# Ordering of the normalised-row stores to expert_d against the reuse of the shared SBUF area by the scan, on four engines

A Trainium2 kernel in raw Bass, reviewed for correctness before it was run.

## The reference

~~~python
import numpy as np
import jax
import jax.numpy as jnp
def _softmax(x, axis=-1):
    return jax.nn.softmax(x, axis=axis)
def _gelu(x):
    return jax.nn.gelu(x, approximate=True)
def _silu(x):
    return jax.nn.silu(x)
def _sigmoid(x):
    return jax.nn.sigmoid(x)
def _layernorm(x, axis=-1, eps=1e-05):
    m = jnp.mean(x, axis=axis, keepdims=True)
    v = jnp.var(x, axis=axis, keepdims=True)
    return (x - m) / jnp.sqrt(v + eps)
def _scatter_add(tgt, idx, src, axis=0):
    return tgt.at[idx].add(src)
def _segment_sum(src, seg, n):
    return jax.ops.segment_sum(src, seg, n)
kernel_name = 'mk_prb_d1_jaxref_r4_d49618'
def setup_inputs(seed: int=0):
    np.random.seed(seed)
    _w = jnp.asarray
    def _L0_attn_setup():
        import jax, jax.numpy as jnp
        import numpy as np
        D_MODEL, D_STATE, D_CONV = (256, 16, 4)
        BATCH, SEQ = (4, 512)
        LN_EPS = 1e-05
        def _causal_depthwise_conv(x_btd, conv_w, conv_b):
            x_bdt = jnp.transpose(x_btd, (0, 2, 1))
            y = jax.lax.conv_general_dilated(x_bdt, conv_w, window_strides=(1,), padding=[(D_CONV - 1, 0)], dimension_numbers=('NCH', 'OIH', 'NCH'), feature_group_count=D_MODEL)
            y = y + conv_b[None, :, None]
            return jnp.transpose(y, (0, 2, 1))
        def _mamba_forward(x, W_in, b_in, conv_w, conv_b, W_bc, b_bc, W_dt, b_dt, A_log, D, W_out, b_out, ln_g, ln_b):
            B_, T, _ = x.shape
            proj = x @ W_in + b_in
            x_ssm, x_gate = jnp.split(proj, 2, axis=-1)
            x_conv = jax.nn.silu(_causal_depthwise_conv(x_ssm, conv_w, conv_b))
            BC = x_conv @ W_bc + b_bc
            Bm, Cm = jnp.split(BC, 2, axis=-1)
            dt = jax.nn.softplus(x_conv @ W_dt + b_dt)
            A = -jnp.exp(A_log)
            def step(h, inp):
                xt, dtt, Bt, Ct = inp
                dA = jnp.exp(dtt[:, :, None] * A)
                h = h * dA + (dtt * xt)[:, :, None] * Bt[:, None, :]
                y = jnp.einsum('bdn,bn->bd', h, Ct) + xt * D
                return (h, y)
            h0 = jnp.zeros((B_, D_MODEL, D_STATE), x.dtype)
            xs = (jnp.swapaxes(x_conv, 0, 1), jnp.swapaxes(dt, 0, 1), jnp.swapaxes(Bm, 0, 1), jnp.swapaxes(Cm, 0, 1))
            _, ys = jax.lax.scan(step, h0, xs)
            y = jnp.swapaxes(ys, 0, 1)
            y = y * jax.nn.silu(x_gate)
            out = y @ W_out + b_out
            res = out + x
            mu = jnp.mean(res, axis=-1, keepdims=True)
            var = jnp.var(res, axis=-1, keepdims=True)
            return (res - mu) * jax.lax.rsqrt(var + LN_EPS) * ln_g + ln_b
        key = jax.random.key(seed)
        ks = jax.random.split(key, 16)
        s_in = 1.0 / np.sqrt(D_MODEL)
        inp = {'x': jax.random.normal(ks[0], (BATCH, SEQ, D_MODEL), dtype=jnp.float32), 'W_in': jax.random.normal(ks[1], (D_MODEL, 2 * D_MODEL), dtype=jnp.float32) * s_in, 'b_in': jnp.zeros((2 * D_MODEL,), jnp.float32), 'conv_w': jax.random.normal(ks[2], (D_MODEL, 1, D_CONV), dtype=jnp.float32) * 0.5, 'conv_b': jnp.zeros((D_MODEL,), jnp.float32), 'W_bc': jax.random.normal(ks[3], (D_MODEL, 2 * D_STATE), dtype=jnp.float32) * s_in, 'b_bc': jnp.zeros((2 * D_STATE,), jnp.float32), 'W_dt': jax.random.normal(ks[4], (D_MODEL, D_MODEL), dtype=jnp.float32) * s_in, 'b_dt': jnp.zeros((D_MODEL,), jnp.float32), 'A_log': jax.random.normal(ks[5], (D_MODEL, D_STATE), dtype=jnp.float32), 'D': jnp.ones((D_MODEL,), jnp.float32), 'W_out': jax.random.normal(ks[6], (D_MODEL, D_MODEL), dtype=jnp.float32) * s_in, 'b_out': jnp.zeros((D_MODEL,), jnp.float32), 'ln_g': jnp.ones((D_MODEL,), jnp.float32), 'ln_b': jnp.zeros((D_MODEL,), jnp.float32)}
        return inp
    _L0_attn_in = _L0_attn_setup()
    def _L0_ffn_setup():
        import jax, jax.numpy as jnp
        import numpy as np
        DIM = 256
        E = 8
        K = 2
        EPS = 1e-05
        def _ln(x, g, b):
            mu = jnp.mean(x, axis=-1, keepdims=True)
            var = jnp.mean(jnp.square(x - mu), axis=-1, keepdims=True)
            return (x - mu) * jax.lax.rsqrt(var + EPS) * g + b
        key = jax.random.key(seed)
        ks = jax.random.split(key, 8)
        H = 2 * DIM
        s_in = 1.0 / np.sqrt(DIM)
        s_h = 1.0 / np.sqrt(H)
        return {'x': jax.random.normal(ks[0], (2, 512, DIM), dtype=jnp.float32), 'gate_w': jax.random.uniform(ks[1], (DIM, E), minval=-s_in, maxval=s_in, dtype=jnp.float32), 'w1': jax.random.uniform(ks[2], (E, DIM, H), minval=-s_in, maxval=s_in, dtype=jnp.float32), 'b1': jax.random.uniform(ks[3], (E, H), minval=-s_in, maxval=s_in, dtype=jnp.float32), 'ln1_g': jnp.ones((E, H), dtype=jnp.float32), 'ln1_b': jnp.zeros((E, H), dtype=jnp.float32), 'w2': jax.random.uniform(ks[4], (E, H, DIM), minval=-s_h, maxval=s_h, dtype=jnp.float32), 'b2': jax.random.uniform(ks[5], (E, DIM), minval=-s_h, maxval=s_h, dtype=jnp.float32), 'ln_g': jnp.ones((DIM,), dtype=jnp.float32), 'ln_b': jnp.zeros((DIM,), dtype=jnp.float32)}
    _L0_ffn_in = _L0_ffn_setup()
    _d = {'L0_attn_x': _L0_attn_in['x'], 'L0_attn_W_in': _L0_attn_in['W_in'], 'L0_attn_b_in': _L0_attn_in['b_in'], 'L0_attn_conv_w': _L0_attn_in['conv_w'], 'L0_attn_conv_b': _L0_attn_in['conv_b'], 'L0_attn_W_bc': _L0_attn_in['W_bc'], 'L0_attn_b_bc': _L0_attn_in['b_bc'], 'L0_attn_W_dt': _L0_attn_in['W_dt'], 'L0_attn_b_dt': _L0_attn_in['b_dt'], 'L0_attn_A_log': _L0_attn_in['A_log'], 'L0_attn_D': _L0_attn_in['D'], 'L0_attn_W_out': _L0_attn_in['W_out'], 'L0_attn_b_out': _L0_attn_in['b_out'], 'L0_attn_ln_g': _L0_attn_in['ln_g'], 'L0_attn_ln_b': _L0_attn_in['ln_b'], 'L0_ffn_gate_w': _L0_ffn_in['gate_w'], 'L0_ffn_w1': _L0_ffn_in['w1'], 'L0_ffn_b1': _L0_ffn_in['b1'], 'L0_ffn_ln1_g': _L0_ffn_in['ln1_g'], 'L0_ffn_ln1_b': _L0_ffn_in['ln1_b'], 'L0_ffn_w2': _L0_ffn_in['w2'], 'L0_ffn_b2': _L0_ffn_in['b2'], 'L0_ffn_ln_g': _L0_ffn_in['ln_g'], 'L0_ffn_ln_b': _L0_ffn_in['ln_b']}
    _x0 = _d['L0_attn_x']
    _d['L0_attn_x'] = jax.random.normal(jax.random.fold_in(jax.random.key(seed), 1), (8, 1024, 256), dtype=_x0.dtype)
    del _x0
    return _d
def reference(L0_attn_x, L0_attn_W_in, L0_attn_b_in, L0_attn_conv_w, L0_attn_conv_b, L0_attn_W_bc, L0_attn_b_bc, L0_attn_W_dt, L0_attn_b_dt, L0_attn_A_log, L0_attn_D, L0_attn_W_out, L0_attn_b_out, L0_attn_ln_g, L0_attn_ln_b, L0_ffn_gate_w, L0_ffn_w1, L0_ffn_b1, L0_ffn_ln1_g, L0_ffn_ln1_b, L0_ffn_w2, L0_ffn_b2, L0_ffn_ln_g, L0_ffn_ln_b):
    def _L0_attn_ref(x, W_in, b_in, conv_w, conv_b, W_bc, b_bc, W_dt, b_dt, A_log, D, W_out, b_out, ln_g, ln_b):
        import jax, jax.numpy as jnp
        import numpy as np
        D_MODEL, D_STATE, D_CONV = (256, 16, 4)
        BATCH, SEQ = (4, 512)
        LN_EPS = 1e-05
        def _causal_depthwise_conv(x_btd, conv_w, conv_b):
            x_bdt = jnp.transpose(x_btd, (0, 2, 1))
            y = jax.lax.conv_general_dilated(x_bdt, conv_w, window_strides=(1,), padding=[(D_CONV - 1, 0)], dimension_numbers=('NCH', 'OIH', 'NCH'), feature_group_count=D_MODEL)
            y = y + conv_b[None, :, None]
            return jnp.transpose(y, (0, 2, 1))
        def _mamba_forward(x, W_in, b_in, conv_w, conv_b, W_bc, b_bc, W_dt, b_dt, A_log, D, W_out, b_out, ln_g, ln_b):
            B_, T, _ = x.shape
            proj = x @ W_in + b_in
            x_ssm, x_gate = jnp.split(proj, 2, axis=-1)
            x_conv = jax.nn.silu(_causal_depthwise_conv(x_ssm, conv_w, conv_b))
            BC = x_conv @ W_bc + b_bc
            Bm, Cm = jnp.split(BC, 2, axis=-1)
            dt = jax.nn.softplus(x_conv @ W_dt + b_dt)
            A = -jnp.exp(A_log)
            def step(h, inp):
                xt, dtt, Bt, Ct = inp
                dA = jnp.exp(dtt[:, :, None] * A)
                h = h * dA + (dtt * xt)[:, :, None] * Bt[:, None, :]
                y = jnp.einsum('bdn,bn->bd', h, Ct) + xt * D
                return (h, y)
            h0 = jnp.zeros((B_, D_MODEL, D_STATE), x.dtype)
            xs = (jnp.swapaxes(x_conv, 0, 1), jnp.swapaxes(dt, 0, 1), jnp.swapaxes(Bm, 0, 1), jnp.swapaxes(Cm, 0, 1))
            _, ys = jax.lax.scan(step, h0, xs)
            y = jnp.swapaxes(ys, 0, 1)
            y = y * jax.nn.silu(x_gate)
            out = y @ W_out + b_out
            res = out + x
            mu = jnp.mean(res, axis=-1, keepdims=True)
            var = jnp.var(res, axis=-1, keepdims=True)
            return (res - mu) * jax.lax.rsqrt(var + LN_EPS) * ln_g + ln_b
        return _mamba_forward(x, W_in, b_in, conv_w, conv_b, W_bc, b_bc, W_dt, b_dt, A_log, D, W_out, b_out, ln_g, ln_b)
    def _L0_ffn_ref(x, gate_w, w1, b1, ln1_g, ln1_b, w2, b2, ln_g, ln_b):
        import jax, jax.numpy as jnp
        import numpy as np
        DIM = 256
        E = 8
        K = 2
        EPS = 1e-05
        def _ln(x, g, b):
            mu = jnp.mean(x, axis=-1, keepdims=True)
            var = jnp.mean(jnp.square(x - mu), axis=-1, keepdims=True)
            return (x - mu) * jax.lax.rsqrt(var + EPS) * g + b
        shape = x.shape
        xf = x.reshape(-1, shape[-1])
        gates = jax.nn.softmax(xf @ gate_w, axis=-1)
        topw, topi = jax.lax.top_k(gates, K)
        topw = topw / jnp.sum(topw, axis=-1, keepdims=True)
        combine = jnp.sum(topw[:, :, None] * jax.nn.one_hot(topi, E, dtype=xf.dtype), axis=1)
        h = jnp.einsum('td,edh->teh', xf, w1) + b1
        h = _ln(h, ln1_g, ln1_b)
        h = jax.nn.gelu(h, approximate=False)
        y = jnp.einsum('teh,ehd->ted', h, w2) + b2
        out = jnp.einsum('ted,te->td', y, combine)
        out = _ln(out + xf, ln_g, ln_b)
        return out.reshape(shape)
    x = L0_attn_x
    xn = _layernorm(x, axis=-1)
    x = x + _L0_attn_ref(xn, L0_attn_W_in, L0_attn_b_in, L0_attn_conv_w, L0_attn_conv_b, L0_attn_W_bc, L0_attn_b_bc, L0_attn_W_dt, L0_attn_b_dt, L0_attn_A_log, L0_attn_D, L0_attn_W_out, L0_attn_b_out, L0_attn_ln_g, L0_attn_ln_b) + _L0_ffn_ref(xn, L0_ffn_gate_w, L0_ffn_w1, L0_ffn_b1, L0_ffn_ln1_g, L0_ffn_ln1_b, L0_ffn_w2, L0_ffn_b2, L0_ffn_ln_g, L0_ffn_ln_b)
    return x
_drawn_inputs = setup_inputs
def setup_inputs(seed=0):
    import zlib
    import numpy as np
    out = dict(_drawn_inputs(seed))
    spreads = {'L0_attn_b_in': (0.0, 0.1),
     'L0_attn_conv_b': (0.0, 0.1),
     'L0_attn_b_bc': (0.0, 0.1),
     'L0_attn_b_dt': (0.0, 0.8),
     'L0_attn_D': (1.0, 0.6),
     'L0_attn_b_out': (0.0, 0.299),
     'L0_attn_ln_g': (1.0, 0.2),
     'L0_attn_ln_b': (0.0, 0.1),
     'L0_ffn_ln1_g': (1.0, 0.6),
     'L0_ffn_ln1_b': (0.0, 0.8),
     'L0_ffn_ln_g': (1.0, 0.2),
     'L0_ffn_ln_b': (0.0, 0.1)}
    factors = {'L0_ffn_b1': 8.0, 'L0_ffn_b2': 8.0}
    for name, (base, spread) in spreads.items():
        noise = np.random.default_rng([zlib.crc32(name.encode()), seed]).standard_normal(out[name].shape)
        drawn = base * np.exp(spread * noise) if base else spread * noise
        out[name] = jnp.asarray(drawn.astype(out[name].dtype))
    for name, factor in factors.items():
        out[name] = (out[name] * factor).astype(out[name].dtype)
    return out
~~~

## The kernel before

This version failed with a data race:

~~~text
RaceCondition: Single-core race (core 0)
WRITE(area) without proper synchronization with prior op READ(area) that updates xn_stored to 128, but this WRITE only waited on xn_stored >= 112. The prior op is SDMA packets on HWDGE queue of Activation (qActDynamicHW) engines 0,1,2,3,4,5,6,7,8,9,10,11,12,13,14,15 (#54 on engine 0).
Prior Instruction I-2395 : ACT DMACopy out=[dt.float32@expert_d_set:R[Activation_tmp_2393][[256, 128], [32768, 8], [1, 256]], R64[Activation_bcreg1_lo:Activation_bcreg1_hi]] in=[dt.float32@area_set:R[Activation_tmp_2383][[17408, 128], [272, 8], [1, 256]], R64[Activation_bcreg1_lo:Activation_bcreg1_hi]] queue=qActDynamicHW mode=Copy oob_is_err=True cce_op=AluOpType.bypass single_packet=False ant_dge_precooked=True  update:S[xn_stored]+=16
Current Instruction I-1697 :  PL Memset out=[dt.float32@area_set+13324:[[17408, 128], [513, 4], [1, 512]]] mode=Const constant=0  update:S[gate_zero]++1
~~~

Parts that the change does not touch are left out, as marked.

~~~python
import numpy as np
import concourse.bass as bass
from concourse import mybir
from contextlib import ExitStack, contextmanager
ALU = mybir.AluOpType
ACT = mybir.ActivationFunctionType
AX = mybir.AxisListType
F32 = mybir.dt.float32
BF16 = mybir.dt.bfloat16
I32 = mybir.dt.int32
BATCH, SEQ, DIM, STATE, TAPS = 8, 1024, 256, 16, 4
EXPERTS, HIDDEN = 8, 512
P = 128
EPS = 1e-5
KD = DIM // P
KH = HIDDEN // P
TOKENS = BATCH * SEQ
ROW = DIM + 16
TOK = EXPERTS
RING = 8
TILES = TOKENS // P
CHUNK = 512
TPC = CHUNK // P
CHUNKS = TOKENS // CHUNK
PAIRS = STATE // 2
SORTED = 2 * TILES + EXPERTS
LAG = 2
AHEAD = 2
REGION = TILES + 1
FFN_TURNS = SORTED
MAMBA_TURNS = CHUNKS * PAIRS
LOADED = FFN_TURNS + 2
IDLE_BLOCKS = LOADED - 2 * TILES
BLOCKS = EXPERTS * REGION + IDLE_BLOCKS
GROUP = 8
TURNS = TILES // GROUP
PARTS = 3
BC = 2 * STATE
TASKS = [None, "gate0", None, "dt0", "dt1", None, "gate1", None]
BC_TURN = 2
CONV_TURN = 2
GATE_TURN = 6
DT_TAKEN = TASKS.index("dt1") + 1
END_BUFS = 4
CONSTS = 22 + 5
# ... lines 46 to 60 left out
def build_program(nc, x, W_in, b_in, conv_w, conv_b, W_bc, b_bc, W_dt, b_dt, A_log, D_skip, W_out, b_out,
# ... lines 62 to 64 left out
    xnT_d = nc.dram_tensor("xnT_d", [CHUNKS + 2, P, KD * CHUNK], F32).ap()
    ssm_d = nc.dram_tensor("ssm_d", [CHUNKS + 2, P, KD * CHUNK], F32).ap()
    sorted_x = nc.dram_tensor("sorted_x", [BLOCKS * P, ROW], F32).ap()
    expert_d = nc.dram_tensor("expert_d", [TOKENS + P, DIM], F32).ap()
    mamba_d = nc.dram_tensor("mamba_d", [TOKENS + CHUNK, DIM], F32).ap()
    B_rows_d = nc.dram_tensor("B_rows_d", [CHUNKS + 1, STATE, CHUNK], F32).ap()
    b1_parts_d = nc.dram_tensor("b1_parts_d", [PARTS, EXPERTS * HIDDEN], BF16).ap()
    b2_parts_d = nc.dram_tensor("b2_parts_d", [PARTS, EXPERTS * DIM], BF16).ap()
    ctx = ExitStack()
    with ctx:
        def sb(name, shape, dt=F32):
            return ctx.enter_context(nc.sbuf_tensor(name, shape, dt))
        def pb(name, shape):
            return ctx.enter_context(nc.psum_tensor(name, shape, F32))
        def sem(name):
            return ctx.enter_context(nc.semaphore(name))
# ... lines 81 to 104 left out
        eps_col = sb("eps_col", [P, 1])
        half_neg = sb("half_neg", [P, 1])
        mean_var = sb("mean_var", [P, TILES, 2])
        rstd = sb("rstd", [P, TILES])
        b_out_rep = sb("b_out_rep", [P, DIM])
        place = sb("place", [P, TILES, 2], I32)
        pad_row = sb("pad_row", [1, EXPERTS], I32)
        row_of = sb("row_of", [1, LOADED], I32)
        expert_of = sb("expert_of", [1, LOADED + AHEAD], I32)
        class Carve:
            def __init__(self, tensor, size):
                self.tensor, self.size, self.at = tensor, size, 0
            def take(self, *shape):
                n = int(np.prod(shape))
                v = self.tensor[:, self.at:self.at + n]
                self.at += n
                assert self.at <= self.size, (self.at, self.size)
                if len(shape) == 2:
                    return v.rearrange("p (a b) -> p a b", a=shape[0])
                if len(shape) == 3:
                    return v.rearrange("p (a b c) -> p a b c", a=shape[0], b=shape[1])
                return v
        area = sb("area", [P, TILES * ROW])
        row_all = area[:, :].rearrange("p (n d) -> p n d", d=ROW)
        row_tok = area[:, :].bitcast(I32).rearrange("p (n d) -> p n d", d=ROW)[:, :, DIM + TOK]
        xn_all = row_all[:, :, 0:DIM]
        scan_area = Carve(area, TILES * ROW)
        xT_in = scan_area.take(KD, CHUNK)
        x_conv = scan_area.take(KD, CHUNK)
        dtx = scan_area.take(KD, CHUNK)
        gate_silu = [scan_area.take(KD, CHUNK)]
        dt_sb = [scan_area.take(KD, CHUNK)]
        FIRST = -(-scan_area.at // ROW)
        gate_silu.append(scan_area.take(KD, CHUNK))
        dt_sb.append(scan_area.take(KD, CHUNK))
        JOIN = KD * CHUNK + 1
        decay_row, inflow_row, h_row = (scan_area.take(n, JOIN + 1) for n in (2, 2, 4))
        decay, inflow, h_sb = (v.rearrange("p b (k t) -> p b k t", k=KD)[:, :, :, 0:CHUNK] for v in (decay_row, inflow_row, h_row))
        scan_more = Carve(sb("more", [P, 7300]), 7300)
        B_rep = [scan_more.take(2, CHUNK) for _ in range(2)]
        xpad = scan_more.take(KD, TAPS - 1 + CHUNK)
        mid = scan_more.take(KD, CHUNK)
        gated = scan_more.take(KD, CHUNK)
        bc_f = scan_more.take(CHUNK)[0:PARTS * BC, :]
        bc_rest = scan_more.take(CHUNK)[0:PARTS * BC, :]
        bc_parts = [scan_more.take(CHUNK // 2)[0:PARTS * BC, :].bitcast(BF16) for _ in range(2)]
        bc_mid = scan_more.take(CHUNK // 2)[0:PARTS * BC, :].bitcast(BF16)
        mo_stage = sb("mo_stage", [P, KD * CHUNK])
        y_sb = mo_stage[:, :].rearrange("p (q d) -> p q d", d=DIM)
        end_area = Carve(area, TILES * ROW)
        ex, emo, er1, exb, en0, en1, eo = ([end_area.take(2, DIM) for _ in range(END_BUFS)] for _ in range(7))
        more_again = Carve(scan_more.tensor, 7300)
        e_g0, e_g1, e_b0, e_b1 = (more_again.take(DIM) for _ in range(4))
        estats = [more_again.take(2, 2, 6) for _ in range(END_BUFS)]
        emv = [more_again.take(2, 2, 2) for _ in range(END_BUFS)]
        ers, enm = ([more_again.take(2, 2) for _ in range(END_BUFS)] for _ in range(2))
        early = Carve(w1_sb[:, :, :, :].rearrange("p e k h -> p (e k h)"), EXPERTS * KD * HIDDEN)
        stage_T = [early.take(KD, TPC, P) for _ in range(2)]
        ring = Carve(w2_sb[:, :, :, :].rearrange("p e k d -> p (e k d)"), EXPERTS * KH * DIM)
        xn_turn = ring.take(GROUP, DIM)
        ssm_stage = [ring.take(KD, CHUNK) for _ in range(2)]
        logits, probs, masked, top1, top2, scratch = (early.take(GROUP, EXPERTS) for _ in range(6))
        count, upto, not_first = (early.take(EXPERTS, GROUP) for _ in range(3))
        row_next, row_base = early.take(EXPERTS), early.take(EXPERTS)
        in_use = early.take(EXPERTS, TILES)
        expert_f, block_f = early.take(LOADED), early.take(LOADED)
        slot_cmp = early.take(LOADED, EXPERTS)
# ... lines 172 to 202 left out
        names = """gate_zero join_zero w_small w_in w_mamba w_ffn w_end biases_in pads_found pad_fill b_split b_split_out b_rows_in consts_pool zeros_ready
            zero_fill x_in ve_ready sqrt_ready xn_ready tr_ready T_copied logits_done xT_store0 xT_store1
            scores_ready exp_ready chosen_ready counts_ready logits_taken placed xn_kept tables_ready pad_ready xn_stored scattered_first scattered dve_chain A_exp diag_ready
            xT_loaded ssm_ready ssm_taken ssm_store0 ssm_store1 gate_ready xpad_free xpad_loaded gate_raw gate_done conv_ready xc_ready bc_ready
            bc_taken bc_rest_ready bc_mid_ready dt_ready bcp_ready soft_taken soft_exp soft_ready dtx_ready seed_done B_stored B_loaded0 B_loaded1 repC_ready
# ... lines 208 to 212 left out
        S = {n: sem(n) for n in names}
# ... lines 214 to 237 left out
        W_SMALL, W_MAMBA = 16 * len(small_loads), 16 * len(mamba_loads)
        W_FFN = 16 * (len(w1_loads) + len(w2_loads) + len(rep_loads))
        @block.sync
        def _(sp):
# ... lines 242 to 251 left out
            sp.dma_start(W_in_sb[:, :, :], W_in.rearrange("(k p) n -> p k n", p=P)).then_inc(S["w_in"], 16)
            with sp.Fori(1, TURNS) as j:
                load_x(j)
            for dst, src in mamba_loads:
                sp.dma_start(dst, src).then_inc(S["w_mamba"], 16)
            sp.wait_ge(S["zeros_ready"], 1)
            sp.wait_ge(S["pad_ready"], 1)
            sp.dma_start(sorted_x[EXPERTS * REGION * P:, :].rearrange("(n p) d -> p n d", p=P),
                         xin[:, :].rearrange("p (a d) -> p a d", a=1).to_broadcast([P, IDLE_BLOCKS, ROW])
                         ).then_inc(S["zero_fill"], 16)
            sp.dma_start(expert_d[TOKENS:, :], y_out[:, 0, :]).then_inc(S["zero_fill"], 16)
            for rows in (xnT_d, ssm_d):
                for k in range(2):
                    sp.dma_start(rows[CHUNKS + k].rearrange("p (n d) -> p n d", d=DIM),
                                 y_out[:, 0, :].rearrange("p (a d) -> p a d", a=1).to_broadcast([P, KD * CHUNK // DIM, DIM])
                                 ).then_inc(S["zero_fill"], 16)
            for dst, src in rep_loads:
                sp.dma_start(dst, src, allow_slow_non_contiguous=True).then_inc(S["w_ffn"], 16)
            sp.wait_ge(S["b_split"], 5)
            sp.dma_start(b1_parts_d.rearrange("r (p c) -> p r c", p=P), bsplit_bf[:, :, 0:32]).then_inc(S["b_split_out"], 16)
            sp.dma_start(b2_parts_d.rearrange("r (p c) -> p r c", p=P), bsplit_bf[:, :, 32:48]).then_inc(S["b_split_out"], 16)
            sp.wait_ge(S["b_split_out"], 32)
            sp.dma_start(b1_rows[:, :, :].rearrange("r e h -> r (e h)"), b1_parts_d).then_inc(S["b_rows_in"], 16)
            sp.dma_start(b2_rows[:, :, :].rearrange("r e h -> r (e h)"), b2_parts_d).then_inc(S["b_rows_in"], 16)
            for dst, src in w1_loads[w1_after:] + w2_loads[w2_after:]:
                sp.dma_start(dst, src).then_inc(S["w_ffn"], 16)
            def load_ssm(g):
                sp.wait_ge(S["xpad_free"], g + 1)
                sp.dma_start(xpad[:, :, TAPS - 1:], ssm_d[bass.ds(g, 1)].rearrange("o p (k t) -> p (o k) t", k=KD)
                             ).then_inc(S["xpad_loaded"], 16)
            sp.wait_ge(S["ssm_store0"], 16 + 16)
            load_ssm(0)
            sp.wait_ge(S["scattered_first"], 16 * 2 * FIRST)
            sp.wait_ge(S["xT_store0"], 16 + 16)
            sp.dma_start(xT_in, xnT_d[0].rearrange("p (k t) -> p k t", k=KD)).then_inc(S["xT_loaded"], 16)
            sp.wait_ge(S["pads_found"], 1)
            for e in range(EXPERTS):
                row = sp.value_load(pad_row[0:1, e:e + 1], min_val=0, max_val=EXPERTS * REGION * P - P)
                sp.dma_start(sorted_x[bass.ds(row, P), :], xin[:, :]).then_inc(S["pad_fill"], 16)
            sp.wait_ge(S["tables_ready"], 1)
            sp.wait_ge(S["xT_store0"], 16 * TURNS + 16)
            sp.wait_ge(S["xT_store1"], 16 * TURNS + 16)
            sp.wait_ge(S["ssm_store0"], 16 * TURNS + 16)
            sp.wait_ge(S["ssm_store1"], 16 * TURNS + 16)
            for dst, src in w1_loads[:w1_after] + w2_loads[:w2_after]:
                sp.dma_start(dst, src).then_inc(S["w_ffn"], 16)
            def load_tile(t, slot):
                row = sp.value_load(row_of[0:1, bass.ds(t, 1)], min_val=0, max_val=BLOCKS * P - P)
                if not (isinstance(t, int) and t == 0):
                    sp.wait_ge(S["xin_T"], t)
                sp.dma_start(xin[:, 0:DIM], sorted_x[bass.ds(row, P), 0:DIM]).then_inc(S["xin_loaded"], 16)
                sp.dma_start(meta[:, slot, :], sorted_x[bass.ds(row, P), DIM:]).then_inc(S["xin_loaded"], 16)
            def load_chunk(g):
                sp.dma_start(xT_in, xnT_d[bass.ds(g, 1)].rearrange("o p (k t) -> p (o k) t", k=KD)).then_inc(S["xT_loaded"], 16)
            def store_B(g):
                sp.wait_ge(S["bc_taken"], g + 1)
                sp.dma_start(B_rows_d[bass.ds(g, 1)].rearrange("o n t -> (o n) t"), bc_f[0:STATE, :]).then_inc(S["B_stored"], 16)
            def load_B(p, g, pr):
                if pr == 0:
                    sp.wait_ge(S["B_stored"], 16 * (g + 1))
                if not isinstance(p, int):
                    sp.wait_ge(S["dbx_done"], 2 * p)
                sp.dma_start(B_rep[pr % 2], B_rows_d[bass.ds(g, 1), 2 * pr:2 * pr + 2, :].to_broadcast([P, 2, CHUNK])
                             ).then_inc(S[f"B_loaded{pr % 2}"], 16)
            def store_mamba(c):
                sp.wait_ge(S["mo_copied"], c + 1)
                sp.dma_start(mamba_d[bass.ds(c * CHUNK, CHUNK), :].rearrange("(q p) d -> p q d", p=P),
# ... lines 319 to 325 left out
            load_B(1, 0, 1)
            sp.wait_ge(S["scattered"], 16 * 2 * (TILES - FIRST))
            sp.wait_ge(S["pad_fill"], 16 * EXPERTS)
            load_tile(0, 0)
# ... lines 330 to 358 left out
            def load_pair(k, q, first=False):
                t0 = (k * END_BUFS + q) * (2 * P)
                if not first:
                    sp.wait_ge(S["e_var"], (k - 1) * END_BUFS + q + 1)
                    sp.wait_ge(S["e_norm"], (k - 1) * END_BUFS + q + 1)
# ... lines 364 to 381 left out
        def _(pool):
# ... lines 383 to 402 left out
                                   base=-(BC * r + STATE), pattern=[[-1, STATE], [0, P]], channel_multiplier=1
                                   ).then_inc(S["pool_consts"], 1)
            pool.memset(ones[:, :], 1.0).then_inc(S["pool_consts"], 1)
            pool.memset(ones_bf[:, :], 1.0).then_inc(S["pool_consts"], 1)
            pool.memset(eps_col[:, :], EPS).then_inc(S["pool_consts"], 1)
            pool.memset(half_neg[:, :], -0.5).then_inc(S["pool_consts"], 1)
            pool.memset(h_T[:, :, :, :], 0.0).then_inc(S["pool_consts"], 1)
            pool.memset(ones_e, 1.0).then_inc(S["pool_consts"], 1)
            pool.memset(not_first, 1.0).then_inc(S["pool_consts"], 1)
            pool.memset(expert_of[:, 0:AHEAD], 0).then_inc(S["pool_consts"], 1)
            for v, step in ((iota_e[:, :], 1), (iota_tile[:, :], P), (slots, 1), (row_next, REGION * P), (row_base, REGION * P)):
                pool.iota(v, pattern=[[step, v.shape[1]]], base=0, channel_multiplier=0,
                          allow_small_or_imprecise_dtypes=True).then_inc(S["pool_consts"], 1)
            pool.wait_ge(S["pool_consts"], CONSTS - 1)
            pool.memset(not_first[:, :, 0:1], 0.0).then_inc(S["pool_consts"], 1)
            for i in range(TILES):
                if i % GROUP == 0:
                    pool.wait_ge(S["xn_kept"], i // GROUP + 1 + 1)
                    pool.wait_ge(S["placed"], i // GROUP + 1)
                for k in range(2):
                    pool.indirect_dma_start(
                        out=sorted_x, out_offset=bass.IndirectOffsetOnAxis(ap=place[:, i, k:k + 1], axis=0),
                        in_=row_all[:, i, :], in_offset=None).then_inc(S["scattered_first" if i < FIRST else "scattered"], 16)
            pool.sem_inc(S["dbx_done"], 2)
            def scatter_y(slot, buf):
                pool.indirect_dma_start(out=expert_d, out_offset=bass.IndirectOffsetOnAxis(ap=meta_tok[:, slot, :], axis=0),
                                        in_=y_out[:, buf, :], in_offset=None, compute_op=ALU.add).then_inc(S["y_stored"], 16)
            def y_at_hand(u):
                pool.wait_ge(S["y_copied"], u + 1 + 1)
                pool.wait_ge(S["y_stored"], 16 * (u + 2))
            pool.wait_ge(S["zero_fill"], 16 * 6)
            scatter_y(0, 0)
            pool.wait_ge(S["scattered"], 16 * 2 * (TILES - FIRST))
            pool.memset(gate_silu[1], 0.0).then_inc(S["gate_zero"], 1)
            pool.memset(h_sb[:, 2:4], 0.0).then_inc(S["gate_zero"], 1)
            for v in (decay_row, inflow_row):
                pool.memset(v[:, :, CHUNK:CHUNK + 1], 0.0).then_inc(S["join_zero"], 1)
            def inflow_of(s, n, k, g, chunk):
                par = n // 2 % 2
                pool.wait_ge(S[f"B_loaded{par}"], 16 * (chunk * (PAIRS // 2) + n // 4 + 1))
                pool.wait_ge(S["scan_done"], s + 2 - k)
                if n == 0:
                    pool.wait_ge(S["dtx_ready"], g + 1)
                pool.tensor_tensor(inflow[:, k], dtx, B_rep[par][:, k].rearrange("p (a t) -> p a t", a=1).to_broadcast([P, KD, CHUNK]),
                                   ALU.mult).then_inc(S["dbx_done"], 1)
            for k in range(2):
                inflow_of(k, k, k, 0, 0)
            with pool.Fori(0, BATCH) as b:
                for half in range(2):
                    for pr in range(PAIRS):
                        c = b * 2 + half
                        s = c * STATE + pr * 2
                        chunk = c + (pr + 1) // PAIRS
                        y_at_hand(c * PAIRS + pr - 1)
                        inflow_of(s + 2, (pr * 2 + 2) % STATE, 0, c + 1, chunk)
                        inflow_of(s + 3, (pr * 2 + 3) % STATE, 1, c + 1, chunk)
                        scatter_y((pr - 1 - LAG) % RING, (pr - 1) % 2)
            for u in range(MAMBA_TURNS - 1, FFN_TURNS + LAG):
                y_at_hand(u)
                scatter_y((u - LAG) % RING, u % 2)
            pool.wait_ge(S["y_stored"], 16 * (FFN_TURNS + LAG + 2))
            pool.wait_ge(S["mo_stored"], 16 * (CHUNKS + 1) + 16)
            pool.wait_ge(S["xT_loaded"], 16 * (CHUNKS + 2))
            pool.wait_ge(S["exp_done"], CHUNKS * STATE + 2)
            pool.wait_ge(S["dbx_done"], CHUNKS * STATE + 2 + 2)
            pool.wait_ge(S["w_end"], 16 * len(end_loads))
            pool.tensor_tensor(e_b0, e_b0, e_b1, ALU.add).then_inc(S["e_bias"], 1)
# ... lines 470 to 475 left out
                pool.tensor_tensor(exb[q], ex[q], e_b0.rearrange("p (o d) -> p o d", o=1).to_broadcast([P, 2, DIM]), ALU.add
                                   ).then_inc(S["e_xb"], 1)
        @block.scalar
        def _(act):
            for name in ("xT_store0", "xT_store1", "ssm_store0", "ssm_store1"):
                act.sem_inc(S[name], 16)
            for dst, src in small_loads:
                act.dma_start(dst, src).then_inc(S["w_small"], 16)
            act.wait_ge(S["pool_consts"], CONSTS)
            def root_of(j):
                act.wait_ge(S["ve_ready"], j + 1)
                nc.scalar.activation(rstd[:, bass.ds(j * GROUP, GROUP)], mean_var[:, bass.ds(j * GROUP, GROUP), 1],
                                     ACT.Sqrt, bias=eps_col[:, 0:1]).then_inc(S["sqrt_ready"], 1)
            def exp_of(j):
                act.wait_ge(S["scores_ready"], j + 1)
                nc.scalar.activation(probs, scratch, ACT.Exp).then_inc(S["exp_ready"], 1)
            def copy_T(j):
                for q in range(GROUP):
                    half, t = q // TPC, q % TPC
                    if t == 0:
                        act.wait_ge(S[f"xT_store{half}"], j * 16 + 16)
                    act.wait_ge(S["tr_ready"], j * GROUP + q + 1 + 1)
                    nc.scalar.activation(stage_T[half][:, :, t, :], psTr[q % 2][:, 0:KD * P].rearrange("p (k t) -> p k t", k=KD),
                                         ACT.Copy).then_inc(S["T_copied"], 1)
                    if t == TPC - 1:
                        act.wait_ge(S["T_copied"], j * GROUP + q + 1)
                        act.dma_start(xnT_d[bass.ds(j * 2 + half, 1)].rearrange("o p n -> p (o n)"),
                                      stage_T[half].rearrange("p k t n -> p (k t n)")).then_inc(S[f"xT_store{half}"], 16)
            def keep(j):
                act.wait_ge(S["xn_ready"], (j + 1) * GROUP)
                nc.scalar.activation(xn_all[:, bass.ds(j * GROUP, GROUP), :], xn_turn[:, :, :], ACT.Copy
                                     ).then_inc(S["xn_kept"], 1)
                act.wait_ge(S["xn_kept"], j + 2)
                act.dma_start(expert_d[bass.ds(j * (GROUP * P), GROUP * P), :].rearrange("(n p) d -> p n d", p=P),
                              xn_all[:, bass.ds(j * GROUP, GROUP), :]).then_inc(S["xn_stored"], 16)
            def take_ssm(j):
                for i in range(2 * KD):
                    half, hd = i // KD, i % KD
                    act.wait_ge(S["ssm_ready"], j * (2 * KD) + i + 1)
                    if hd == 0:
                        act.wait_ge(S[f"ssm_store{half}"], j * 16 + 16)
                    nc.scalar.activation(ssm_stage[half][:, hd], ssm_bank[i], ACT.Identity, bias=b_in_sb[:, hd:hd + 1]
                                         ).then_inc(S["ssm_taken"], 1)
                    if hd == KD - 1:
                        act.wait_ge(S["ssm_taken"], j * (2 * KD) + i + 1)
                        act.dma_start(ssm_d[bass.ds(j * 2 + half, 1)].rearrange("o p n -> p (o n)"),
                                      ssm_stage[half].rearrange("p k t -> p (k t)")).then_inc(S[f"ssm_store{half}"], 16)
            act.wait_ge(S["w_small"], W_SMALL)
            act.sem_inc(S["xn_kept"], 1)
            root_of(0)
            copy_T(0)
            keep(0)
            with act.Fori(0, TURNS - 1) as j:
                root_of(j + 1)
                exp_of(j)
                take_ssm(j)
                copy_T(j + 1)
                keep(j + 1)
            take_ssm(TURNS - 1)
            exp_of(TURNS - 1)
            nc.scalar.activation(A_sb[:, :, :], A_sb[:, :, :], ACT.Exp).then_inc(S["A_exp"], 1)
            act.wait_ge(S["A_exp"], 1)
            nc.scalar.activation(A_sb[:, :, :], A_sb[:, :, :], ACT.Copy, scale=-1.0).then_inc(S["A_exp"], 1)
            act.wait_ge(S["A_exp"], 2)
            act.sem_inc(S["gelu_done"], 1)
            act.sem_inc(S["y_copied"], 1)
            def decay_of(s, n, k, g, par):
# ... lines 543 to 548 left out
            def copy_xT(t):
                act.wait_ge(S["xin_T"], t + 1)
                if isinstance(t, int) and t == 0:
                    act.wait_ge(S["y_ready"], 1)
                else:
# ... lines 554 to 579 left out
            def take(name, g, par):
                hd = int(name[-1]) if name[-1].isdigit() else 0
                if name[:4] == "gate":
                    act.wait_ge(S["gate_ready"], 2 * g + hd + 1)
                    nc.scalar.activation(gate_silu[par][:, hd], psB[:, :], ACT.Identity, bias=b_in_sb[:, KD + hd:KD + hd + 1]
                                         ).then_inc(S["gate_raw"], 1)
                elif name == "bc":
                    if not isinstance(g, int):
                        act.wait_ge(S["B_stored"], 16 * g)
                    act.wait_ge(S["bc_ready"], g + 1)
                    nc.scalar.activation(bc_f, psB[0:PARTS * BC, :], ACT.Identity, bias=b_bc_sb[:, 0:1])
                    nc.scalar.activation(bc_parts[par], psB[0:PARTS * BC, :], ACT.Identity, bias=b_bc_sb[:, 0:1]
                                         ).then_inc(S["bc_taken"], 1)
                elif name[:2] == "dt":
                    act.wait_ge(S["dt_ready"], 2 * g + hd + 1)
                    nc.scalar.activation(mid[:, hd], psB[:, :], ACT.Abs, bias=b_dt_sb[:, hd:hd + 1])
                    nc.scalar.activation(dt_sb[par][:, hd], psB[:, :], ACT.Relu, bias=b_dt_sb[:, hd:hd + 1]
                                         ).then_inc(S["soft_taken"], 1)
            def bc_middle(g, par):
                act.wait_ge(S["bc_rest_ready"], g + 1)
                nc.scalar.activation(bc_mid, bc_rest, ACT.Copy)
                nc.scalar.activation(bc_parts[par][BC:2 * BC, :], bc_rest[BC:2 * BC, :], ACT.Copy).then_inc(S["bc_mid_ready"], 1)
            def conv_silu(g):
                act.wait_ge(S["conv_ready"], g + 1)
                nc.scalar.activation(x_conv, mid, ACT.Silu).then_inc(S["xc_ready"], 1)
            def copy_sum(c):
                act.wait_ge(S["sum_done"], c * PAIRS + 2)
                act.wait_ge(S["mo_stored"], c * 16 + 16)
                nc.scalar.activation(y_sb[:, :, :], psY[:, :].rearrange("p (q d) -> p q d", q=TPC), ACT.Copy
                                     ).then_inc(S["y_taken"], 1)
            def gate_silu_of(g, par):
                act.wait_ge(S["gate_raw"], 2 * g + 2)
                nc.scalar.activation(gate_silu[par], gate_silu[par], ACT.Silu).then_inc(S["gate_done"], 1)
            def soft_exp(g):
                act.wait_ge(S["soft_taken"], 2 * g + 2)
                nc.scalar.activation(mid, mid, ACT.Exp, scale=-1.0).then_inc(S["soft_exp"], 1)
            def soft_ln(g):
                act.wait_ge(S["soft_exp"], g + 1)
                nc.scalar.activation(mid, mid, ACT.Ln, bias=1.0).then_inc(S["soft_ready"], 1)
            act.wait_ge(S["scattered_first"], 16 * 2 * FIRST)
            for name in ("gate0", "gate1"):
                take(name, 0, 0)
            conv_silu(0)
            with_exp()
            take("bc", 0, 0)
            bc_middle(0, 0)
            take("dt0", 0, 0)
            take("dt1", 0, 0)
            soft_exp(0)
            soft_ln(0)
            act.wait_ge(S["gate_zero"], 2)
            act.sem_inc(S["gate_done"], 1)
            for k in range(2):
                decay_of(k, k, k, 0, 0)
            copy_xT(0)
            with act.Fori(0, BATCH) as b:
                for half in range(2):
                    for pr in range(PAIRS):
                        c = b * 2 + half
                        u = c * PAIRS + pr
                        s = c * STATE + pr * 2
                        g, ahead = c + 1, 1 - half
                        state = [(pr * 2 + 2 + k) % STATE for k in range(2)]
                        par = half if pr < PAIRS - 1 else ahead
                        e, e_y = expert(u), expert(u - LAG)
                        if pr == 0:
                            copy_sum(c)
                        decay_of(s + 2, state[0], 0, g, par)
                        decay_of(s + 3, state[1], 1, g, par)
                        hidden_root(u)
                        copy_xT(u + 1)
                        if pr > 0 and TASKS[pr - 1] is not None:
                            take(TASKS[pr - 1], g, ahead)
                        if pr == BC_TURN + 3:
# ... lines 654 to 699 left out
            PAIRS_E = TILES // 2
# ... lines 701 to 715 left out
        def _(pe):
# ... lines 717 to 729 left out
            RANKS_AFTER = GROUP - 3
# ... lines 731 to 746 left out
            def project_ssm(j):
                if isinstance(j, int):
                    pe.wait_ge(S["w_in"], 16)
                for i in range(2 * KD):
                    half, hd = i // KD, i % KD
                    if i == 2 * KD - 1:
                        pe.wait_ge(S["ssm_taken"], j * (2 * KD) + 1)
                    elif not isinstance(j, int):
                        pe.wait_ge(S["ssm_taken"], (j - 1) * (2 * KD) + (2 * KD if i == 0 else i + 1))
                    for k in range(KD):
# ... lines 757 to 765 left out
            transposes(0, False)
            with pe.Fori(0, TURNS - 1) as j:
                transposes(j + 1, True)
            pe.wait_ge(S["w_mamba"], W_MAMBA)
            pe.wait_ge(S["diag_ready"], KD)
            def transpose_x(t):
                pe.wait_ge(S["xin_loaded"], 32 * (t + 1))
                if not (isinstance(t, int) and t == 0):
                    pe.wait_ge(S["xT_copied"], t)
                if not (isinstance(t, int) and t < 2):
                    pe.wait_ge(S["y_copied"], t - 1 + 1)
                for k in range(KD):
# ... lines 778 to 818 left out
            def seed(c):
                if c is not None:
                    pe.wait_ge(S["mo_copied"], c + 1)
                for q in range(TPC):
# ... lines 823 to 838 left out
            def task(name, g):
                hd = int(name[-1]) if name[-1].isdigit() else 0
                if name[:4] == "gate":
                    pe.wait_ge(S["xT_loaded"], 16 * (g + 1))
# ... lines 843 to 854 left out
            def project_out(c):
# ... lines 856 to 860 left out
                m.then_inc(S["out_ready"], 1)
            pe.wait_ge(S["ssm_taken"], 2 * KD * TURNS)
            order = ["gate0", "gate1", "bc", "dt0", "dt1"]
            for at, name in enumerate(order):
# ... lines 865 to 867 left out
                if name == "bc":
                    ranks(TURNS - 1)
            wait_taken("dt1", 0)
            pe.wait_ge(S["tables_ready"], 1)
# ... lines 872 to 884 left out
            with pe.Fori(0, BATCH) as b:
                for half in range(2):
                    for pr in range(PAIRS):
# ... lines 888 to 908 left out
                        elif TASKS[pr] == "gate1":
                            wait_taken("dt1", g)
                        if TASKS[pr] is not None:
                            task(TASKS[pr], g)
                        if pr == 0:
# ... lines 914 to 948 left out
        def _(dve):
            V = nc.vector
# ... lines 951 to 1041 left out
            STEPS_B = 1 + 3 + 2 * 6 + 2 + 4 + 6 + 4
            statistics(0)
            normalise(0)
            with dve.Fori(0, TURNS - 1) as j:
                with chain.turn(j, TURNS - 1, 2 * GROUP + 1 + STEPS_B):
                    statistics(j + 1)
                    scores(j)
# ... lines 1049 to 1133 left out
            dve.wait_ge(S["w_small"], W_SMALL)
            for hd in range(KD):
                V.tensor_scalar(diagD[:, hd, :], ident[:, :], D_sb[:, hd:hd + 1], None, ALU.mult).then_inc(S["diag_ready"], 1)
            for hd in range(KD):
                convolve(0, hd)
            pad_left(False)
            scores(TURNS - 1)
            choices(TURNS - 1)
            places(TURNS - 1)
            V.tensor_copy(pad_row[:, :], row_next[0:1, :]).then_inc(S["pads_found"], 1)
            step(V.tensor_tensor(row_base[:, :], row_next[:, :], row_base[:, :], ALU.subtract))
            step(V.tensor_tensor(in_use, row_base[:, :].rearrange("p (e o) -> p e o", o=1).to_broadcast([P, EXPERTS, TILES]),
                                 iota_tile[:, :].rearrange("p (o t) -> p o t", o=1).to_broadcast([P, EXPERTS, TILES]), ALU.is_gt))
            step(V.tensor_reduce(tiles_of[:, :], in_use, AX.X, ALU.add))
            step(V.tensor_tensor_scan(tiles_end[:, :], ones_e, tiles_of[:, :], 0.0, ALU.mult, ALU.add))
            step(V.tensor_scalar(skipped[:, :], tiles_of[:, :], -1.0, float(REGION), ALU.mult, ALU.add))
            shape = [1, LOADED, EXPERTS]
            along = lambda v: v[0:1, :].rearrange("p (o e) -> p o e", o=1).to_broadcast(shape)
            step(V.tensor_tensor(slot_cmp[0:1], slots[0:1, :].rearrange("p (t o) -> p t o", o=1).to_broadcast(shape),
                                 along(tiles_end), ALU.is_ge))
            step(V.tensor_reduce(expert_f[0:1, :], slot_cmp[0:1], AX.X, ALU.add))
            step(V.tensor_scalar(expert_f[0:1, :], expert_f[0:1, :], float(EXPERTS - 1), None, ALU.min))
            step(V.tensor_copy(expert_of[:, AHEAD:], expert_f[0:1, :]))
            step(V.tensor_tensor(slot_cmp[0:1], slot_cmp[0:1], along(skipped), ALU.mult))
            step(V.tensor_reduce(block_f[0:1, :], slot_cmp[0:1], AX.X, ALU.add))
            step(V.tensor_tensor(block_f[0:1, :], block_f[0:1, :], slots[0:1, :], ALU.add))
            step(V.tensor_scalar(block_f[0:1, :], block_f[0:1, :], float(P), None, ALU.mult))
            V.tensor_copy(row_of[:, :], block_f[0:1, :]).then_inc(S["tables_ready"], 1)
            bc_residue(0, 0)
            bc_lowest(0, 0)
            finish_dt(0, 0)
            dve.wait_ge(S["seed_done"], 1)
            dve.wait_ge(S["scattered"], 16 * 2 * (TILES - FIRST))
            dve.wait_ge(S["join_zero"], 2)
            PER_CHUNK = KD * TAPS - 1 + 1
            with dve.Fori(0, BATCH) as b:
                with chain.turn(b, BATCH, 2 * PER_CHUNK + PAIRS):
                    for half in range(2):
                        for pr in range(PAIRS):
                            c = b * 2 + half
                            u = c * PAIRS + pr
                            g, ahead = c + 1, 1 - half
                            scan_of(u, pr * 2, 0, half)
                            scan_of(u, pr * 2 + 1, 1, half)
                            if half == 0:
                                keep_last(u, pr * 2)
                            hidden_stats(u)
                            if pr == 1:
                                copy_mo(c)
                            times_C(u, pr * 2, 0, half)
                            times_C(u, pr * 2 + 1, 1, half)
                            hidden_norm(u)
                            if pr == 0:
                                gate(c, ahead)
                            if pr in (CONV_TURN - 1, CONV_TURN):
                                convolve(g, pr - CONV_TURN + 1)
                            if pr == CONV_TURN:
                                pad_left(half == 0)
                            if pr == BC_TURN + 2:
                                bc_residue(g, ahead)
                            if pr == BC_TURN + 3:
                                bc_lowest(g, ahead)
                            if pr == DT_TAKEN + 1:
                                finish_dt(g, ahead)
            gate(CHUNKS, 1)
            copy_mo(CHUNKS)
            with dve.Fori(MAMBA_TURNS, FFN_TURNS) as u:
# ... lines 1201 to 1233 left out
            PAIRS_E = TILES // 2
            PER_PAIR = 2 + 4
# ... lines 1236 to 1250 left out
_INS = ['L0_attn_x', 'L0_attn_W_in', 'L0_attn_b_in', 'L0_attn_conv_w', 'L0_attn_conv_b', 'L0_attn_W_bc', 'L0_attn_b_bc',
# ... lines 1252 to 1254 left out
def kernel(**inputs):
# ... lines 1256 to 1261 left out
    for name in _INS:
        a = _np.ascontiguousarray(inputs[name])
        arrays[name] = a
        args.append(nc.dram_tensor(name, a.shape, _mybir.dt.from_np(a.dtype), kind="ExternalInput").ap())
    args.append(nc.dram_tensor("out", (BATCH, SEQ, DIM), F32, kind="ExternalOutput").ap())
# ... lines 1267 to 1270 left out
~~~

## The change

The normalised rows kept in `area` are stored to `expert_d` by the Activation queue, and the scan's buffers are later carved out of the same bytes. The change makes every engine that first writes those bytes wait for the stores that read them. Buffers in the first 19 rows wait for three turns of stores (`FIRST_TURNS`), and the rest wait for all eight. The stores themselves are issued one at a time, so that a partial count of `xn_stored` names definite turns.

~~~diff
--- before.py
+++ after.py
@@ -134,8 +134,9 @@
         dtx = scan_area.take(KD, CHUNK)
         gate_silu = [scan_area.take(KD, CHUNK)]
         dt_sb = [scan_area.take(KD, CHUNK)]
         FIRST = -(-scan_area.at // ROW)
+        FIRST_TURNS = -(-FIRST // GROUP)
         gate_silu.append(scan_area.take(KD, CHUNK))
         dt_sb.append(scan_area.take(KD, CHUNK))
         JOIN = KD * CHUNK + 1
         decay_row, inflow_row, h_row = (scan_area.take(n, JOIN + 1) for n in (2, 2, 4))
@@ -281,8 +282,9 @@
                              ).then_inc(S["xpad_loaded"], 16)
             sp.wait_ge(S["ssm_store0"], 16 + 16)
             load_ssm(0)
             sp.wait_ge(S["scattered_first"], 16 * 2 * FIRST)
+            sp.wait_ge(S["xn_stored"], 16 * FIRST_TURNS)
             sp.wait_ge(S["xT_store0"], 16 + 16)
             sp.dma_start(xT_in, xnT_d[0].rearrange("p (k t) -> p k t", k=KD)).then_inc(S["xT_loaded"], 16)
             sp.wait_ge(S["pads_found"], 1)
             for e in range(EXPERTS):
@@ -432,8 +434,9 @@
                 pool.wait_ge(S["y_stored"], 16 * (u + 2))
             pool.wait_ge(S["zero_fill"], 16 * 6)
             scatter_y(0, 0)
             pool.wait_ge(S["scattered"], 16 * 2 * (TILES - FIRST))
+            pool.wait_ge(S["xn_stored"], 16 * TURNS)
             pool.memset(gate_silu[1], 0.0).then_inc(S["gate_zero"], 1)
             pool.memset(h_sb[:, 2:4], 0.0).then_inc(S["gate_zero"], 1)
             for v in (decay_row, inflow_row):
                 pool.memset(v[:, :, CHUNK:CHUNK + 1], 0.0).then_inc(S["join_zero"], 1)
@@ -505,8 +508,10 @@
                 act.wait_ge(S["xn_ready"], (j + 1) * GROUP)
                 nc.scalar.activation(xn_all[:, bass.ds(j * GROUP, GROUP), :], xn_turn[:, :, :], ACT.Copy
                                      ).then_inc(S["xn_kept"], 1)
                 act.wait_ge(S["xn_kept"], j + 2)
+                if not isinstance(j, int):
+                    act.wait_ge(S["xn_stored"], 16 * j)
                 act.dma_start(expert_d[bass.ds(j * (GROUP * P), GROUP * P), :].rearrange("(n p) d -> p n d", p=P),
                               xn_all[:, bass.ds(j * GROUP, GROUP), :]).then_inc(S["xn_stored"], 16)
             def take_ssm(j):
                 for i in range(2 * KD):
@@ -616,8 +621,9 @@
             def soft_ln(g):
                 act.wait_ge(S["soft_exp"], g + 1)
                 nc.scalar.activation(mid, mid, ACT.Ln, bias=1.0).then_inc(S["soft_ready"], 1)
             act.wait_ge(S["scattered_first"], 16 * 2 * FIRST)
+            act.wait_ge(S["xn_stored"], 16 * FIRST_TURNS)
             for name in ("gate0", "gate1"):
                 take(name, 0, 0)
             conv_silu(0)
             with_exp()
@@ -1163,8 +1169,9 @@
             bc_lowest(0, 0)
             finish_dt(0, 0)
             dve.wait_ge(S["seed_done"], 1)
             dve.wait_ge(S["scattered"], 16 * 2 * (TILES - FIRST))
+            dve.wait_ge(S["xn_stored"], 16 * TURNS)
             dve.wait_ge(S["join_zero"], 2)
             PER_CHUNK = KD * TAPS - 1 + 1
             with dve.Fori(0, BATCH) as b:
                 with chain.turn(b, BATCH, 2 * PER_CHUNK + PAIRS):
~~~

## The check

The check is the build for the chip, then a run in the instruction-level simulator with its race detector on. The run must end, and the outputs must be finite and agree with the reference within bounds. The ways it can end:

A. it passes
B. a data race: two accesses to the same memory (SBUF, PSUM or DRAM) that nothing orders, a PSUM bank conflict among them
C. a semaphore race: a wait that different increments can meet, or an increment or clear that is not ordered with a wait and can change what the wait sees
D. deadlock or hang: instructions wait on each other for ever, whether the build finds the cycle, the simulator stops, or the run times out
E. NaN or inf turns up in an output or on the way
F. wrong values: finite, but they differ from the reference by more than the check allows
G. a read of memory that was never written or still holds another tile's data, or an access out of bounds
H. the build refuses the kernel: no space, an operand or instruction that the hardware rules do not allow, or a check of the builder such as low-precision accumulation
I. the chip stops the program with an error

## The review, before the run

**Layout.** `ROW` is 272.
- `xT_in`, `x_conv`, `dtx`, `gate_silu[0]` and `dt_sb[0]` take 5 × 1024 = 5120 elements, so `FIRST` = 19 and `FIRST_TURNS` = 3. Three turns cover rows 0–23, which contain all five buffers.
- `gate_silu[1]` starts at 5120, inside row 18. `dt_sb[1]` starts at 6144, `decay_row` at 7168, `inflow_row` at 9220 and `h_row` at 11272.
- `h_sb[:, 2:4]` starts at 13324, the address in the old report. `h_row` ends at 15376, inside row 56, which is the first row of turn 7. The upper buffers therefore need all eight stores, 16 × 8 = 128.

**Counts on `xn_stored`.** `keep(0)` and `keep(1)` to `keep(7)` issue eight DMAs of 16, total 128. In the loop `keep(j + 1)` gets a runtime value, so the wait is 16, 32, … 112 before the store that raises the count to 32, … 128. Each wait equals what earlier stores already promise, so none is unreachable.

**Partial waits.** The Trainium skill's "DMA: Bandwidth & Descriptors" says that two in-flight DMAs on one semaphore can satisfy a count before the first has landed. That would break `sp.wait_ge(S["xn_stored"], 16 * FIRST_TURNS)`. The added ACT wait keeps one store in flight: turn 3 is issued only after 48 is complete. So 48 can only mean turns 0–2, and 128 is the full total.

**Writers of `area` after the stores.**
- SP writes `xT_in` (rows 0–3) after the wait for 48.
- ACT writes `gate_silu[0]`, `x_conv` and `dt_sb[0]` (rows 3–18) after its own wait for 48.
- DVE writes `dtx` in `finish_dt(0, 0)`. It needs `soft_ready`, which ACT raises after that same wait.
- Pool's memsets of `gate_silu[1]`, `h_sb[:, 2:4]` and the join columns, and its later `inflow` writes, follow `pool.wait_ge(S["xn_stored"], 16 * TURNS)`.
- ACT's first `decay_of` follows `act.wait_ge(S["gate_zero"], 2)`, and both `gate_zero` increments follow Pool's wait for 128.
- DVE's scans wait for 128 directly.

**Row 18 and the scatter.** Of the two scatter semaphores, Pool waits only for `scattered` before it writes 5120. The scatter of row 18 counts on `scattered_first`, on the same Pool queue ahead of the later scatters. The old report credits 112 to a Pool write that shows no direct wait on `xn_stored`. That fits a detector that follows queue order and transitive waits. The old run also passed the `gate_silu[1]` memset before it stopped at 13324.

**DRAM `expert_d`.** Stores write rows 0–8191. Real `scatter_y` accumulations start after Pool's wait for 128 and are serialised by `y_at_hand`: 1 + 128 + 11 = 140 scatters, matching the final `FFN_TURNS + LAG + 2` = 140. `scatter_y(0, 0)` runs before the new wait. It should touch only the padding rows, which `zero_fill` = 96 covers, provided that the omitted initialisation of `meta` points there.

**Deadlock.** The stores depend on DVE's `xn_ready`, on the ACT copy and on earlier stores. They depend on nothing behind the new SP, Pool or DVE waits. SP has issued every `load_x` before it waits.

**Build.** No semaphore is added. `16 * j` on a runtime value has a precedent in `act.wait_ge(S["B_stored"], 16 * g)`.

**NaN, values, bounds.** The change moves no data, shape or dtype. Whatever the later phases compute is untouched.

**Least trust.** The old run stopped at the start of the scan, so everything after it is unproven for this version. The weakest spot is `scatter_y(0, 0)` reading slot 0 of `meta` while SP's `load_tile(0, 0)` rewrites that slot. The shown lines give no direct wait between them, and seven lines just before are omitted. The offset counting (`u + 2`, `y_copied` + 1) is consistent throughout, which suggests settled code.

Chances: A 0.71, B 0.14, C 0.03, D 0.03, E 0.01, F 0.05, G 0.01, H 0.01, I 0.01.

Forecast: A

## The result

The version failed with a data race.

~~~text
RaceCondition: Single-core race (core 0)
WRITE(meta) without proper synchronization with prior op READ(meta) that updates y_stored to 16, but this WRITE only waited on y_stored >= 0. The current op is SDMA packets on HWDGE queue of SP (qSPDynamicHW) engines 0,1,2,3,4,5,6,7,8,9,10,11,12,13,14,15 (#60 on engine 0).
Prior Instruction I-1695 :  PL DMACopy out=[dt.float32@expert_d_set:[[256, 8320], [1, 256]]] in=[dt.float32@y_out_set:[[512, 128], [1, 256]], dt.int32@meta_set+8:[[128, 128], [1, 1]], R[Pool_last_index_1693]] queue=qPoolDynamic mode=Copy oob_is_err=True cce_op=AluOpType.add single_packet=False ant_dge_precooked=False  update:S[y_stored]+=16
Current Instruction I-282 :  SP DMACopy out=[dt.float32@meta_set:[[128, 128], [1, 16]], R64[SP_bcreg0_lo:SP_bcreg0_hi]] in=[dt.float32@sorted_x_set:R[SP_tmp_280][[272, 128], [1, 16]], R64[SP_bcreg0_lo:SP_bcreg0_hi]] queue=qSPDynamicHW mode=Copy oob_is_err=True cce_op=AluOpType.bypass single_packet=False ant_dge_precooked=True  update:S[xin_loaded]+=16
~~~

## The repair

A later version passed the same check. Against the failing version:

~~~diff
--- before.py
+++ after.py
@@ -356,18 +356,19 @@
             sp.wait_ge(S["mo_stored"], 16 * (CHUNKS + 1) + 16)
             sp.wait_ge(S["exp_done"], CHUNKS * STATE + 2)
             sp.wait_ge(S["dbx_done"], CHUNKS * STATE + 2 + 2)
             for dst, src in end_loads:
                 sp.dma_start(dst, src).then_inc(S["w_end"], 16)
             def load_pair(k, q, first=False):
                 t0 = (k * END_BUFS + q) * (2 * P)
                 if not first:
                     sp.wait_ge(S["e_var"], (k - 1) * END_BUFS + q + 1)
+                    sp.wait_ge(S["e_xb"], (k - 1) * END_BUFS + q + 1)
                     sp.wait_ge(S["e_norm"], (k - 1) * END_BUFS + q + 1)
                 sp.dma_start(ex[q], x[bass.ds(t0, 2 * P), :].rearrange("(n p) d -> p n d", p=P)).then_inc(S[f"ex_in{q}"], 16)
                 sp.dma_start(emo[q], mamba_d[bass.ds(t0 + CHUNK, 2 * P), :].rearrange("(n p) d -> p n d", p=P)).then_inc(S[f"ex_in{q}"], 16)
                 sp.dma_start(er1[q], expert_d[bass.ds(t0, 2 * P), :].rearrange("(n p) d -> p n d", p=P)).then_inc(S[f"ex_in{q}"], 16)
             def store_pair(k, q):
                 t0 = (k * END_BUFS + q) * (2 * P)
                 sp.wait_ge(S[f"e_done{q}"], k + 1 + 1)
                 sp.dma_start(out[bass.ds(t0, 2 * P), :].rearrange("(n p) d -> p n d", p=P), eo[q]).then_inc(S[f"e_store{q}"], 16)
             for q in range(END_BUFS):
@@ -427,19 +428,19 @@
                         in_=row_all[:, i, :], in_offset=None).then_inc(S["scattered_first" if i < FIRST else "scattered"], 16)
             pool.sem_inc(S["dbx_done"], 2)
             def scatter_y(slot, buf):
                 pool.indirect_dma_start(out=expert_d, out_offset=bass.IndirectOffsetOnAxis(ap=meta_tok[:, slot, :], axis=0),
                                         in_=y_out[:, buf, :], in_offset=None, compute_op=ALU.add).then_inc(S["y_stored"], 16)
             def y_at_hand(u):
                 pool.wait_ge(S["y_copied"], u + 1 + 1)
                 pool.wait_ge(S["y_stored"], 16 * (u + 2))
             pool.wait_ge(S["zero_fill"], 16 * 6)
-            scatter_y(0, 0)
+            scatter_y((-2 - LAG) % RING, 0)
             pool.wait_ge(S["scattered"], 16 * 2 * (TILES - FIRST))
             pool.wait_ge(S["xn_stored"], 16 * TURNS)
             pool.memset(gate_silu[1], 0.0).then_inc(S["gate_zero"], 1)
             pool.memset(h_sb[:, 2:4], 0.0).then_inc(S["gate_zero"], 1)
             for v in (decay_row, inflow_row):
                 pool.memset(v[:, :, CHUNK:CHUNK + 1], 0.0).then_inc(S["join_zero"], 1)
             def inflow_of(s, n, k, g, chunk):
                 par = n // 2 % 2
                 pool.wait_ge(S[f"B_loaded{par}"], 16 * (chunk * (PAIRS // 2) + n // 4 + 1))
~~~

## Which parts matter

Each of these was run through the same check:

- only the part of the repair at lines 365 to 365 (from `sp.wait_ge(S["e_norm"], (k - 1) * END_BUFS + q + 1)`) of the failing version: failed with a data race, as before
- only the part of the repair at lines 436 to 436 (from `scatter_y(0, 0)`) of the failing version: failed with a data race ("RaceCondition: Single-core race (core 0) / WRITE(area) without proper synchronization with prior op READ(area) which is Pool instruction #566, but this WRITE is only synchronized with Pool instructions through #552. The current op is SDMA packets on HWDGE queue of SP (qSPDynamicHW) engines 0,1,2,3,4,5,6,7,8,9,10,11,12,13,14,15 (#544 on engine 0). / Prior Instruction I-2112 :  PL TensorTensor wait:S[ex_in0]>=48 out=[dt.float32@area_set+6144:[[17408, 128], [1, 512]]] in=[dt.float32@area_set:[[17408, 128], [1, 512]], dt.float32@more_set+512:[[7300, 128], [0")

## Why

The racing pair is the first `scatter_y` on Pool and the first `load_tile` on SP. Both use slot 0 of `meta`.

Pool's prologue runs `pool.wait_ge(S["zero_fill"], 16 * 6)` and then `scatter_y(0, 0)`. That DMA takes its row offsets from `meta_tok[:, slot, :]` with slot 0. The report shows this as `dt.int32@meta_set+8:[[128, 128], [1, 1]]`: a row of `meta` is `RING` × 16 = 128 elements, and offset 8 is column `TOK` of slot 0. It is the first DMA that counts on `y_stored`, hence "updates y_stored to 16".

SP runs `load_tile(0, 0)`, whose second DMA writes `meta[:, slot, :]` and matches `meta_set:[[128, 128], [1, 16]]`. Just before it SP waits for `scattered` and `pad_fill`. Pool issues `scatter_y(0, 0)` after the scatters counted by `scattered`, and it increments a different semaphore, so `scattered` says nothing about it. For `t` = 0 even the `xin_T` wait is skipped. "only waited on y_stored >= 0" shows that no omitted line supplies the order either.

The change under review did not create this. None of its lines touches these two. The previous run stopped earlier, at a Pool memset of `area`. That report is gone, and the added `xn_stored` waits remain in the version that passed.

The repair's line `scatter_y((-2 - LAG) % RING, 0)` removes the fault. The loop's scatter uses `(pr - 1 - LAG) % RING`, which for turn −1 is slot 5. Turns 0 and 1 take slots 6 and 7, and turn 2 takes slot 0, holding tile 0. The prologue scatter is turn −2, so its slot is −4 mod 8 = 4. The literal 0 pointed at the very slot that SP fills first.

Slot 4 is next due for tile 4. By then `load_tile` waits for `xin_T` ≥ 4. The transpose of tile 3 waits for `y_copied` ≥ 3, which is two real copies beyond the initial increment. The link from those copies back to `y_stored` lies in omitted lines, so that step is inferred. This is a cure and not a relabelling: the early access moves to a slot with real waits in front of its next writer.

The runs of the parts decide the roles. With only the `scatter_y` line changed, the `meta` report disappears and a second race shows: SP writes `area` while a Pool `TensorTensor` reads it at offset 0, which is `ex[0]`, and writes offset 6144, which is `exb[0]`. With only the `e_xb` wait added, the run fails as before.

The `e_xb` line therefore has nothing to do with the reported fault. It cures a separate race in the final phase: `load_pair` refilled `ex[q]` after waiting for `e_var` and `e_norm`, but not for Pool's read that counts on `e_xb`. Pair (k−1, q) is the ((k−1) × `END_BUFS` + q + 1)-th such increment if Pool takes the pairs in that order, which is the count the repair waits for. Both lines are needed to pass.

The evidence does not settle what `meta` slot 4 holds at the prologue, because its initialisation is omitted. An alternative, an SP wait for `y_stored` ≥ 16 before `load_tile(0, 0)`, is not run.

## On a chip

The missing order is real on a chip too: the Trainium skill's "DMA: Bandwidth & Descriptors" says that sharing a queue or engine does not order two DMAs and that the ordering a kernel author has is the completion semaphore, so the scatter could take tile 0's row numbers instead of the initial ones. The harm looks narrow, since the code uses `y_out[:, 0, :]` as the zero-fill source and the scatter would then add zeros. The same page warns that an accumulating DMA can lose another write to the same bytes, and `scatter_y(0, 0)` is issued before Pool's new wait for the `expert_d` stores; no run here shows such damage.

## The review in hindsight

The review named the exact pair, "`scatter_y(0, 0)` reading slot 0 of `meta` while SP's `load_tile(0, 0)` rewrites that slot", and noted that "The shown lines give no direct wait between them". It still forecast A and left B at 0.14.

The step that went wrong is "The offset counting (`u + 2`, `y_copied` + 1) is consistent throughout, which suggests settled code." It checked the semaphore offsets but not the slot arguments. At `pr` = 0, which scatters turn −1, `(pr - 1 - LAG) % RING` gives 5, so the turn before it should use 4. The prologue passes 0, the slot that SP loads first.

The omitted lines could have held a wait on `y_stored`, so certainty was not available. The odd slot number was in plain sight, though, and it made the shared slot look like a slip rather than a design.

The second race was not mentioned. `load_pair` shows waits only for `e_var` and `e_norm`, while Pool's read of `ex[q]` counts on `e_xb`; omitted lines might have covered it. The review did say of the code after the old stop that "everything after it is unproven for this version", but it did not examine the ordering of that phase.

The count of 140 scatters and the `FIRST_TURNS` arithmetic are sound. The waits they support are still present in the version that passed.

## What to carry to other kernels

When a race report ended the old run early, the code after that stop has not been proven by that run, so trace its buffers, with the earlier accesses to them, as if they were new. For a ring driven by a formula in a loop, put the prologue's turn numbers into the same formula; a literal slot that disagrees can collide with the first real load. A DMA that reads an offset table holds the table until its own completion count arrives, and a wait on another semaphore, counted by DMAs issued before it on the same queue, does not cover it. Before a buffer is refilled, list every engine and every DMA that reads it and look for a wait that covers the last read of each.
